# Tile order of the pair products on the tensor engine, and leaving out the zero blocks of the within-tile ("half") steps

A Trainium2 kernel in raw Bass, reviewed for correctness before it was run.

## The reference

~~~python
import numpy as np
import jax
import jax.numpy as jnp
def _softmax(x, axis=-1):
    return jax.nn.softmax(x, axis=axis)
def _gelu(x):
    return jax.nn.gelu(x, approximate=True)
def _silu(x):
    return jax.nn.silu(x)
def _sigmoid(x):
    return jax.nn.sigmoid(x)
def _layernorm(x, axis=-1, eps=1e-05):
    m = jnp.mean(x, axis=axis, keepdims=True)
    v = jnp.var(x, axis=axis, keepdims=True)
    return (x - m) / jnp.sqrt(v + eps)
def _scatter_add(tgt, idx, src, axis=0):
    return tgt.at[idx].add(src)
def _segment_sum(src, seg, n):
    return jax.ops.segment_sum(src, seg, n)
kernel_name = 'mk_dlrm_tower_d1_rec_r8_158832'
def setup_inputs(seed: int=0):
    np.random.seed(seed)
    _w = jnp.asarray
    def _rec_inputs():
        import jax
        import jax.numpy as jnp
        _tk = jax.random.key(seed)
        dense_ctx = jax.random.normal(jax.random.fold_in(_tk, 190), (2048, 16), jnp.float32)
        ids = jnp.stack([jax.random.randint(jax.random.fold_in(_tk, 200 + f), (2048,), 0, v, jnp.int32) for f, v in enumerate([125000, 1000, 12500, 1000, 125000, 1250, 125000, 1250, 1000, 1000, 1000, 1000, 1000, 1000, 1000, 1250, 1250, 12500, 1000, 1000, 1250, 1000, 1000, 1250, 12500, 12500, 12500, 1250, 1000, 1000, 12500, 1250, 12500, 1250, 1250, 1250, 1250, 1250, 1250, 1250])], axis=1)
        tbl_0 = 0.05 * jax.random.normal(jax.random.fold_in(_tk, 500 + 0), (125000, 64), jnp.float32)
        tbl_1 = 0.05 * jax.random.normal(jax.random.fold_in(_tk, 500 + 1), (1000, 64), jnp.float32)
        tbl_2 = 0.05 * jax.random.normal(jax.random.fold_in(_tk, 500 + 2), (12500, 64), jnp.float32)
        tbl_3 = 0.05 * jax.random.normal(jax.random.fold_in(_tk, 500 + 3), (1000, 64), jnp.float32)
        tbl_4 = 0.05 * jax.random.normal(jax.random.fold_in(_tk, 500 + 4), (125000, 64), jnp.float32)
        tbl_5 = 0.05 * jax.random.normal(jax.random.fold_in(_tk, 500 + 5), (1250, 64), jnp.float32)
        tbl_6 = 0.05 * jax.random.normal(jax.random.fold_in(_tk, 500 + 6), (125000, 64), jnp.float32)
        tbl_7 = 0.05 * jax.random.normal(jax.random.fold_in(_tk, 500 + 7), (1250, 64), jnp.float32)
        tbl_8 = 0.05 * jax.random.normal(jax.random.fold_in(_tk, 500 + 8), (1000, 64), jnp.float32)
        tbl_9 = 0.05 * jax.random.normal(jax.random.fold_in(_tk, 500 + 9), (1000, 64), jnp.float32)
        tbl_10 = 0.05 * jax.random.normal(jax.random.fold_in(_tk, 500 + 10), (1000, 64), jnp.float32)
        tbl_11 = 0.05 * jax.random.normal(jax.random.fold_in(_tk, 500 + 11), (1000, 64), jnp.float32)
        tbl_12 = 0.05 * jax.random.normal(jax.random.fold_in(_tk, 500 + 12), (1000, 64), jnp.float32)
        tbl_13 = 0.05 * jax.random.normal(jax.random.fold_in(_tk, 500 + 13), (1000, 64), jnp.float32)
        tbl_14 = 0.05 * jax.random.normal(jax.random.fold_in(_tk, 500 + 14), (1000, 64), jnp.float32)
        tbl_15 = 0.05 * jax.random.normal(jax.random.fold_in(_tk, 500 + 15), (1250, 64), jnp.float32)
        tbl_16 = 0.05 * jax.random.normal(jax.random.fold_in(_tk, 500 + 16), (1250, 64), jnp.float32)
        tbl_17 = 0.05 * jax.random.normal(jax.random.fold_in(_tk, 500 + 17), (12500, 64), jnp.float32)
        tbl_18 = 0.05 * jax.random.normal(jax.random.fold_in(_tk, 500 + 18), (1000, 64), jnp.float32)
        tbl_19 = 0.05 * jax.random.normal(jax.random.fold_in(_tk, 500 + 19), (1000, 64), jnp.float32)
        tbl_20 = 0.05 * jax.random.normal(jax.random.fold_in(_tk, 500 + 20), (1250, 64), jnp.float32)
        tbl_21 = 0.05 * jax.random.normal(jax.random.fold_in(_tk, 500 + 21), (1000, 64), jnp.float32)
        tbl_22 = 0.05 * jax.random.normal(jax.random.fold_in(_tk, 500 + 22), (1000, 64), jnp.float32)
        tbl_23 = 0.05 * jax.random.normal(jax.random.fold_in(_tk, 500 + 23), (1250, 64), jnp.float32)
        tbl_24 = 0.05 * jax.random.normal(jax.random.fold_in(_tk, 500 + 24), (12500, 64), jnp.float32)
        tbl_25 = 0.05 * jax.random.normal(jax.random.fold_in(_tk, 500 + 25), (12500, 64), jnp.float32)
        tbl_26 = 0.05 * jax.random.normal(jax.random.fold_in(_tk, 500 + 26), (12500, 64), jnp.float32)
        tbl_27 = 0.05 * jax.random.normal(jax.random.fold_in(_tk, 500 + 27), (1250, 64), jnp.float32)
        tbl_28 = 0.05 * jax.random.normal(jax.random.fold_in(_tk, 500 + 28), (1000, 64), jnp.float32)
        tbl_29 = 0.05 * jax.random.normal(jax.random.fold_in(_tk, 500 + 29), (1000, 64), jnp.float32)
        tbl_30 = 0.05 * jax.random.normal(jax.random.fold_in(_tk, 500 + 30), (12500, 64), jnp.float32)
        tbl_31 = 0.05 * jax.random.normal(jax.random.fold_in(_tk, 500 + 31), (1250, 64), jnp.float32)
        tbl_32 = 0.05 * jax.random.normal(jax.random.fold_in(_tk, 500 + 32), (12500, 64), jnp.float32)
        tbl_33 = 0.05 * jax.random.normal(jax.random.fold_in(_tk, 500 + 33), (1250, 64), jnp.float32)
        tbl_34 = 0.05 * jax.random.normal(jax.random.fold_in(_tk, 500 + 34), (1250, 64), jnp.float32)
        tbl_35 = 0.05 * jax.random.normal(jax.random.fold_in(_tk, 500 + 35), (1250, 64), jnp.float32)
        tbl_36 = 0.05 * jax.random.normal(jax.random.fold_in(_tk, 500 + 36), (1250, 64), jnp.float32)
        tbl_37 = 0.05 * jax.random.normal(jax.random.fold_in(_tk, 500 + 37), (1250, 64), jnp.float32)
        tbl_38 = 0.05 * jax.random.normal(jax.random.fold_in(_tk, 500 + 38), (1250, 64), jnp.float32)
        tbl_39 = 0.05 * jax.random.normal(jax.random.fold_in(_tk, 500 + 39), (1250, 64), jnp.float32)
        _rk = jax.random.fold_in(_tk, 7)
        W_top1 = 0.0354441 * jax.random.normal(jax.random.fold_in(_tk, 801), (796, 512), jnp.float32)
        W_top2 = 0.0441942 * jax.random.normal(jax.random.fold_in(_tk, 802), (512, 256), jnp.float32)
        W_top3 = 0.0625 * jax.random.normal(jax.random.fold_in(_tk, 803), (256, 1), jnp.float32)
        b_top1 = jnp.zeros((512,), jnp.float32)
        b_top2 = jnp.zeros((256,), jnp.float32)
        return (dense_ctx, ids, tbl_0, tbl_1, tbl_2, tbl_3, tbl_4, tbl_5, tbl_6, tbl_7, tbl_8, tbl_9, tbl_10, tbl_11, tbl_12, tbl_13, tbl_14, tbl_15, tbl_16, tbl_17, tbl_18, tbl_19, tbl_20, tbl_21, tbl_22, tbl_23, tbl_24, tbl_25, tbl_26, tbl_27, tbl_28, tbl_29, tbl_30, tbl_31, tbl_32, tbl_33, tbl_34, tbl_35, tbl_36, tbl_37, tbl_38, tbl_39, W_top1, b_top1, W_top2, b_top2, W_top3)
    dense_ctx, ids, tbl_0, tbl_1, tbl_2, tbl_3, tbl_4, tbl_5, tbl_6, tbl_7, tbl_8, tbl_9, tbl_10, tbl_11, tbl_12, tbl_13, tbl_14, tbl_15, tbl_16, tbl_17, tbl_18, tbl_19, tbl_20, tbl_21, tbl_22, tbl_23, tbl_24, tbl_25, tbl_26, tbl_27, tbl_28, tbl_29, tbl_30, tbl_31, tbl_32, tbl_33, tbl_34, tbl_35, tbl_36, tbl_37, tbl_38, tbl_39, W_top1, b_top1, W_top2, b_top2, W_top3 = _rec_inputs()
    def _L0_rec_setup():
        import jax, jax.numpy as jnp
        import numpy as np
        def _pair_indices(num_fields):
            i_idx, j_idx = np.triu_indices(num_fields, k=1)
            return (jnp.asarray(i_idx), jnp.asarray(j_idx))
        key = jax.random.key(seed)
        k1, k2 = jax.random.split(key)
        B, F, D = (256, 40, 64)
        P = F * (F - 1) // 2
        x = jax.random.normal(k1, (B, F, D), dtype=jnp.float32)
        W = jax.random.normal(k2, (P, D, D), dtype=jnp.float32) * (1.0 / np.sqrt(D))
        return {'x': x, 'W': W}
    _L0_rec_all = _L0_rec_setup()
    _L0_rec_in = {k: v for k, v in _L0_rec_all.items() if k in ('W',)}
    del _L0_rec_all
    return {'dense_ctx': dense_ctx, 'ids': ids, 'tbl_0': tbl_0, 'tbl_1': tbl_1, 'tbl_2': tbl_2, 'tbl_3': tbl_3, 'tbl_4': tbl_4, 'tbl_5': tbl_5, 'tbl_6': tbl_6, 'tbl_7': tbl_7, 'tbl_8': tbl_8, 'tbl_9': tbl_9, 'tbl_10': tbl_10, 'tbl_11': tbl_11, 'tbl_12': tbl_12, 'tbl_13': tbl_13, 'tbl_14': tbl_14, 'tbl_15': tbl_15, 'tbl_16': tbl_16, 'tbl_17': tbl_17, 'tbl_18': tbl_18, 'tbl_19': tbl_19, 'tbl_20': tbl_20, 'tbl_21': tbl_21, 'tbl_22': tbl_22, 'tbl_23': tbl_23, 'tbl_24': tbl_24, 'tbl_25': tbl_25, 'tbl_26': tbl_26, 'tbl_27': tbl_27, 'tbl_28': tbl_28, 'tbl_29': tbl_29, 'tbl_30': tbl_30, 'tbl_31': tbl_31, 'tbl_32': tbl_32, 'tbl_33': tbl_33, 'tbl_34': tbl_34, 'tbl_35': tbl_35, 'tbl_36': tbl_36, 'tbl_37': tbl_37, 'tbl_38': tbl_38, 'tbl_39': tbl_39, 'W_top1': W_top1, 'b_top1': b_top1, 'W_top2': W_top2, 'b_top2': b_top2, 'W_top3': W_top3, 'L0_rec_W': _L0_rec_in['W']}
def reference(dense_ctx, ids, tbl_0, tbl_1, tbl_2, tbl_3, tbl_4, tbl_5, tbl_6, tbl_7, tbl_8, tbl_9, tbl_10, tbl_11, tbl_12, tbl_13, tbl_14, tbl_15, tbl_16, tbl_17, tbl_18, tbl_19, tbl_20, tbl_21, tbl_22, tbl_23, tbl_24, tbl_25, tbl_26, tbl_27, tbl_28, tbl_29, tbl_30, tbl_31, tbl_32, tbl_33, tbl_34, tbl_35, tbl_36, tbl_37, tbl_38, tbl_39, W_top1, b_top1, W_top2, b_top2, W_top3, L0_rec_W):
    import jax
    import jax.numpy as jnp
    def _L0_rec_ref(x, W):
        import jax, jax.numpy as jnp
        import numpy as np
        def _pair_indices(num_fields):
            i_idx, j_idx = np.triu_indices(num_fields, k=1)
            return (jnp.asarray(i_idx), jnp.asarray(j_idx))
        B, F, D = x.shape
        i_idx, j_idx = _pair_indices(F)
        vi = x[:, i_idx, :]
        vj = x[:, j_idx, :]
        viW = jnp.einsum('bpd,pde->bpe', vi, W)
        out = jnp.einsum('bpe,bpe->bp', viW, vj)
        return out
    e = jnp.stack([tbl_0[ids[:, 0]], tbl_1[ids[:, 1]], tbl_2[ids[:, 2]], tbl_3[ids[:, 3]], tbl_4[ids[:, 4]], tbl_5[ids[:, 5]], tbl_6[ids[:, 6]], tbl_7[ids[:, 7]], tbl_8[ids[:, 8]], tbl_9[ids[:, 9]], tbl_10[ids[:, 10]], tbl_11[ids[:, 11]], tbl_12[ids[:, 12]], tbl_13[ids[:, 13]], tbl_14[ids[:, 14]], tbl_15[ids[:, 15]], tbl_16[ids[:, 16]], tbl_17[ids[:, 17]], tbl_18[ids[:, 18]], tbl_19[ids[:, 19]], tbl_20[ids[:, 20]], tbl_21[ids[:, 21]], tbl_22[ids[:, 22]], tbl_23[ids[:, 23]], tbl_24[ids[:, 24]], tbl_25[ids[:, 25]], tbl_26[ids[:, 26]], tbl_27[ids[:, 27]], tbl_28[ids[:, 28]], tbl_29[ids[:, 29]], tbl_30[ids[:, 30]], tbl_31[ids[:, 31]], tbl_32[ids[:, 32]], tbl_33[ids[:, 33]], tbl_34[ids[:, 34]], tbl_35[ids[:, 35]], tbl_36[ids[:, 36]], tbl_37[ids[:, 37]], tbl_38[ids[:, 38]], tbl_39[ids[:, 39]]], axis=1)
    z = _L0_rec_ref(e, L0_rec_W)
    z = z.reshape(z.shape[0], -1)
    h = jnp.concatenate([z, dense_ctx], axis=1)
    h = jnp.maximum(h @ W_top1 + b_top1, 0.0)
    h = jnp.maximum(h @ W_top2 + b_top2, 0.0)
    y = h @ W_top3
    return y
_drawn_inputs = setup_inputs
def setup_inputs(seed=0):
    import zlib
    import numpy as np
    out = dict(_drawn_inputs(seed))
    spreads = {'b_top1': (0.0, 0.1), 'b_top2': (0.0, 0.1)}
    factors = {}
    for name, (base, spread) in spreads.items():
        noise = np.random.default_rng([zlib.crc32(name.encode()), seed]).standard_normal(out[name].shape)
        drawn = base * np.exp(spread * noise) if base else spread * noise
        out[name] = jnp.asarray(drawn.astype(out[name].dtype))
    for name, factor in factors.items():
        out[name] = (out[name] * factor).astype(out[name].dtype)
    return out
~~~

## The kernel before

This version passed the check below.

~~~python
import concourse.bass as bass
from concourse import mybir
from contextlib import ExitStack
import itertools
BATCH, FIELDS, DIM = 2048, 40, 64
PAIRS = FIELDS * (FIELDS - 1) // 2
DENSE, H1, H2 = 16, 512, 256
P = 128
CB = 512
CHUNKS = BATCH // CB
SUB = CB // P
T = FIELDS // 2
FT = 4
FF = 2 * FT
ROW_TILES = list(range(FT, T))
ROW_EVERY = 1.6
ROW_RING = 3
REDUCE_LAG = 3
VECTOR_EVERY = 5
TILE = 32
TILES = P // TILE
SUMB = 2
PRING = 7
LAG = 4
UBUF = 3
GRING = 4
SLOT = 5
WRING = 7
Z_FIRST = (0, 66, 130)
ZTWO = 2
TSTEPS = T // 2
M1, M2 = H1 // P, H2 // P
TOP_GROUPS = M1 + M2 + 1
TOP_EVERY = 6
TRANSPOSE_LEAD = 2
LANDING = 9
FIELD_STEPS = 3.8
FIRST_PART = 48
SECOND_CHUNK = 140
def pair(i, j):
    return i * FIELDS - i * (i + 1) // 2 + (j - i - 1)
def make_steps():
    columns, present = [], {}
    for t in range(T):
        present[t] = len(columns)
        columns += [("col", k, t) for k in range(FT if t in ROW_TILES else 0, t)]
        if t % 4 == 3:
            columns += [("half", t - 3), ("half", t - 1)]
    rows = [("row", t, s) for t in ROW_TILES for s in range(SUB)]
    steps, units, n_units = [], [], 0
    row_units = {}
    next_row = 0
    for m in range(len(columns) + 1):
        while rows and (m == len(columns) or
                        m >= max(present[rows[0][1]], next_row)):
            step = rows.pop(0)
            next_row = max(m, next_row) + ROW_EVERY
            if step[1] not in row_units:
                n_units += -n_units % (WRING * SLOT) if n_units % (WRING * SLOT) > WRING * SLOT - FT else 0
                row_units[step[1]] = n_units
                n_units += FT
            steps.append(step)
            units.append([row_units[step[1]]])
        if m < len(columns):
            steps.append(columns[m])
            units.append([n_units])
            n_units += 1
    n_units += -n_units % SLOT
    return columns, steps, units, n_units
COLUMN_STEPS, WHOLE, WHOLE_UNITS, N_UNITS = make_steps()
WSLOTS = N_UNITS // SLOT
assert WSLOTS * SLOT == N_UNITS
def make_first():
    steps, units = [], []
    for q in range(PARTS):
        held = None
        for step, unit in zip(WHOLE, WHOLE_UNITS):
            if step[0] == "row":
                if step[2] % PARTS == 0:
                    steps.append(("row", step[1], q * SUB // PARTS + step[2] // PARTS))
                    units.append(unit)
            elif held is None:
                held = step, unit
            else:
                steps.append(("two", held[0], step, q))
                units.append(held[1] + unit)
                held = None
        assert held is None
    return steps, units
PARTS = 2
FIRST, FIRST_UNITS = make_first()
N = len(WHOLE)
assert len(FIRST) == N
STEPS = [FIRST] + [WHOLE] * (CHUNKS - 1)
UNITS = [FIRST_UNITS] + [WHOLE_UNITS] * (CHUNKS - 1)
COLUMNS = [[n for n, s in enumerate(steps) if s[0] != "row"] for steps in STEPS]
ROWS = [[n for n, s in enumerate(steps) if s[0] == "row"] for steps in STEPS]
N_COLUMNS = len(COLUMN_STEPS)
assert all(len(x) == N_COLUMNS for x in COLUMNS)
GROUPS = len(Z_FIRST)
LAST_GROUP = GROUPS - 1
LAST_BLOCK = 2 * LAST_GROUP
ROW_BLOCK = LAST_BLOCK + 1
ROW_BLOCKS = len(ROW_TILES) * 2 * FF // P
ZG = ROW_BLOCK + ROW_BLOCKS
DENSE_ROW = 112
LASTK = DENSE_ROW + DENSE
H2_BLOCK = 2
def parts(c):
    return range(PARTS) if c == 0 else range(1)
def samples(c, q):
    width = CB // len(parts(c))
    return slice(q * width, (q + 1) * width)
def blocks_of(c, q):
    count = SUB // len(parts(c))
    return range(q * count, (q + 1) * count)
def part_of(c, n):
    return n * len(parts(c)) // N
def stream(c, q):
    return q if c == 0 else PARTS - 1 + c
STREAMS = stream(CHUNKS - 1, 0) + 1
def slots_of(c, n):
    width = FT if STEPS[c][n][0] == "row" else 1
    return sorted({x // SLOT for u in UNITS[c][n] for x in (u, u + width - 1)})
for n in ROWS[-1]:
    assert WHOLE_UNITS[n][0] // (WRING * SLOT) == (WHOLE_UNITS[n][0] + FT - 1) // (WRING * SLOT)
SLOT_DONE = {}
for c in range(CHUNKS):
    for n in range(N):
        for s in slots_of(c, n):
            SLOT_DONE[stream(c, part_of(c, n)), s] = c * N + n
def w_load(p, s):
    return p * -(-(WSLOTS - s % WRING) // WRING) + s // WRING + 1
def w_before(p, s):
    return (p, s - WRING) if s >= WRING else (p - 1, max(x for x in range(WSLOTS) if x % WRING == s))
def group_at(m):
    return max(g for g in range(GROUPS) if Z_FIRST[g] <= m)
def make_places():
    out, count = [], [0] * GROUPS
    for m, step in enumerate(COLUMN_STEPS):
        g = group_at(m)
        sums = []
        for halves in (((0, 1), (1, 0)),) if step[0] == "half" else (((0, 0), (0, 1)), ((1, 0), (1, 1))):
            k = count[g]
            count[g] += 1
            for h, e in halves:
                if g < LAST_GROUP:
                    sums.append((h, e, e, k % TILES, k // TILES))
                else:
                    sums.append((h, e, 0, 2 * e + k % 2, k // 2))
        out.append(sums)
    assert max(count[:LAST_GROUP]) <= P and TILE * 3 + (count[-1] + 1) // 2 <= DENSE_ROW
    return out
PLACES = make_places()
Z_LAST = {}
for m, sums in enumerate(PLACES):
    for h, e, bank, cg, r in sums:
        Z_LAST[group_at(m), bank, cg] = m, h, e
def make_batches():
    out = []
    for c in range(CHUNKS):
        width = len(parts(c))
        batches = []
        for q in parts(c):
            for g in range(GROUPS):
                end = Z_FIRST[g + 1] if g < LAST_GROUP else N_COLUMNS
                for m in range(Z_FIRST[g], end, SUMB * width):
                    batches.append((q, g, range(m, min(m + SUMB * width, end))))
        out.append(batches)
    return out
BATCHES = make_batches()
SUMS_BEFORE = [sum(len(BATCHES[x]) for x in range(c)) for c in range(CHUNKS)]
def last_product(c, j):
    q, _, columns = BATCHES[c][j]
    return (q * N_COLUMNS + columns[-1]) // len(parts(c))
PRODUCT_SUMMED = {}
for c in range(CHUNKS):
    for j in range(len(BATCHES[c])):
        for x in range(last_product(c, j - 1) + 1 if j else 0, last_product(c, j) + 1):
            PRODUCT_SUMMED[c * N_COLUMNS + x] = SUMS_BEFORE[c] + j + 1
Z_GROUPS = {}
for c in range(CHUNKS):
    for j, (q, g, _) in enumerate(BATCHES[c]):
        Z_GROUPS[c, g, q] = j
Z_ORDER = list(Z_GROUPS)
TOPS = [(1, m, ZG) for m in range(M1)] + [(2, m, M1) for m in range(M2)] + [(3, 0, M2)]
assert len(TOPS) == TOP_GROUPS
def tiles_used(step):
    if step[0] == "two":
        return tiles_used(step[1]) + tiles_used(step[2])
    return [step[1], step[2]] if step[0] == "col" else [step[1]] if step[0] == "row" else [step[1], step[1] + 1]
def make_needs():
    needs = {}
    for c in range(CHUNKS):
        for n, s in enumerate(STEPS[c]):
            for t in tiles_used(s):
                needs.setdefault((c, part_of(c, n), t // 2), n)
    return needs
NEEDS = make_needs()
def make_reducers():
    on_scalar, on_vector = [], []
    for c in range(CHUNKS):
        for r, n in enumerate(ROWS[c]):
            (on_vector if r % VECTOR_EVERY == VECTOR_EVERY - 1 else on_scalar).append(c * N + n)
    return on_scalar, on_vector
ON_SCALAR, ON_VECTOR = make_reducers()
def reduced_in(c, which):
    return sum(x < (c + 1) * N for x in which)
def issue_step(c, q, f):
    if c == 0 and q == 0:
        return 0
    i, j = f // 4, f % 4
    here = NEEDS[c, q, i]
    before = NEEDS[c, q, i - 1] if i else here - 4
    in_time = c * N + before + j * (here - before) / 4 - 14
    steady = SECOND_CHUNK + FIELD_STEPS * ((c - 1) * FIELDS + f) if c else FIRST_PART + FIELD_STEPS / PARTS * f
    return max(1, int(min(in_time, steady)))
TRANSPOSES = [(c, i, q) for c in range(CHUNKS) for q in parts(c) for i in range(TSTEPS)]
TURN_OF = {x: n for n, x in enumerate(TRANSPOSES)}
def make_gathers():
    order, rings, counts = [], {}, {}
    filled = {}
    for c in range(CHUNKS):
        for q in parts(c):
            for t in range(T):
                place = ("first", t)
                if t >= FT:
                    rings[c, q, t] = len(rings)
                    place = ("ring", rings[c, q, t] % GRING)
                filled[place] = filled.get(place, 0) + 2 * len(blocks_of(c, q))
                counts[c, q, t] = filled[place]
                order.append((c, q, t))
    return order, rings, counts
GATHERS, RING_USE, GATHERED = make_gathers()
RING_ORDER = list(RING_USE)
def make_order():
    out = []
    transposes = []
    for c, i, q in TRANSPOSES:
        need = c * N + NEEDS[c, q, i]
        if c == 0 and q == 0:
            at = max(need - TRANSPOSE_LEAD, 0)
        else:
            issued = issue_step(c, q, 4 * i + 3)
            at = max(min(need - TRANSPOSE_LEAD, issued + LANDING), c * N - N + 1)
            assert at >= issued
        transposes.append((at, c, i, q))
    sums = [(c, j) for c in range(CHUNKS) for j in range(len(BATCHES[c]))]
    tops = []
    reduces, turns = [], []
    def add_sum():
        at, j = sums.pop(0)
        out.append(("sum", at, j))
        q, g, _ = BATCHES[at][j]
        if Z_GROUPS[at, g, q] == j:
            out.append(("copy z", at, g, q))
        return at, j
    for c in range(CHUNKS):
        for n in range(N):
            while transposes and transposes[0][0] <= c * N + n:
                out.append(("transpose",) + transposes.pop(0)[1:])
            out.append(("pairs", c, n))
            if n in ROWS[c]:
                reduces.append((c * N + n + REDUCE_LAG, c, n))
            while reduces and reduces[0][0] <= c * N + n:
                _, at, r = reduces.pop(0)
                out.append(("reduce", at, r))
                if r == ROWS[at][-1]:
                    turns.append((c * N + n + LAG, at))
            while turns and turns[0][0] <= c * N + n:
                out.append(("turn", turns.pop(0)[1]))
            while sums and sums[0][0] * N + COLUMNS[sums[0][0]][last_product(*sums[0])] + LAG <= c * N + n:
                at, j = add_sum()
                if j == len(BATCHES[at]) - 1:
                    tops = [("top", at, group) for group in range(TOP_GROUPS)]
                elif tops and j % TOP_EVERY == 0:
                    out.append(tops.pop(0))
    for _, at, r in reduces:
        out.append(("reduce", at, r))
        if r == ROWS[at][-1]:
            turns.append((0, at))
    for _, c in turns:
        out.append(("turn", c))
    while sums:
        add_sum()
    out += [("top", CHUNKS - 1, group) for group in range(TOP_GROUPS)]
    return out
ORDER = make_order()
USES = [o for o in ORDER if o[0] in ("pairs", "transpose", "turn", "top")]
BUFFER = {o: i % UBUF for i, o in enumerate(USES)}
BEFORE = {o: USES[i - UBUF] if i >= UBUF else None for i, o in enumerate(USES)}
Z_COPIES = [o[1:] if o[0] == "copy z" else (o[1], ROW_BLOCK, 0) for o in ORDER if o[0] in ("copy z", "turn")]
Z_COPY = {x: i + 1 for i, x in enumerate(Z_COPIES)}
def pair_tower(nc, ids, tables, w_pairs, dense, w1, b1, w2, b2, w3, y):
    f32 = mybir.dt.float32
    i32, u32 = mybir.dt.int32, mybir.dt.uint32
    ALU = mybir.AluOpType
    ACT = mybir.ActivationFunctionType
    ctx = ExitStack()
    with ctx:
        def sb(name, shape, dt=f32):
            return ctx.enter_context(nc.sbuf_tensor(name, shape, dt))
        def sem(name):
            return ctx.enter_context(nc.semaphore(name))
        weights = sb("weights", [P, WRING * SLOT * P])
        index = sb("index", [P, CHUNKS * SUB * FIELDS], i32)
        first_fields = sb("first_fields", [P, 2, SUB, FF * DIM])
        gathered = sb("gathered", [P, GRING, SUB, P])
        emb = sb("emb", [P, 2 * T, CB])
        prod = sb("prod", [P, PRING, 2, CB])
        row_prod = sb("row_prod", [P, ROW_RING, 2, FF * DIM])
        row_prod_v = sb("row_prod_v", [P, 2, FF * DIM])
        row_sums = sb("row_sums", [P, SUB, ROW_BLOCKS * P])
        z = sb("z", [P, ZG + ZTWO, CB])
        h1 = sb("h1", [P, M1, CB])
        h2 = z[:, H2_BLOCK:H2_BLOCK + M2, :]
        ysb = h1[0:1, 0, :]
        w12s = sb("w12s", [P, 2, ZG, P])
        w3s = sb("w3s", [P, M2])
        b1s = sb("b1s", [P, M1])
        b2s = sb("b2s", [P, M2])
        ident = sb("ident", [P, P])
        band = sb("band", [P, 2 * TILE - 1])
        u = ctx.enter_context(nc.psum_tensor("u", [P, UBUF, 2, CB], f32))
        zacc = ctx.enter_context(nc.psum_tensor("zacc", [P, 2, CB], f32))
        index_loaded = sem("index_loaded")
        small_loaded = sem("small_loaded")
        w12_loaded = [sem(f"w12_loaded{i}") for i in (0, 1)]
        dense_loaded = sem("dense_loaded")
        ident_made = sem("ident_made")
        band_made = sem("band_made")
        w_loaded = [sem(f"w_loaded{i}") for i in range(WRING)]
        first_gathered = [sem(f"first_gathered{t}") for t in range(FT)]
        rows_gathered = [sem(f"rows_gathered{i}") for i in range(GRING)]
        rows_transposed = sem("rows_transposed")
        emb_ready = sem("emb_ready")
        rows_reduced = sem("rows_reduced")
        rows_reduced_v = sem("rows_reduced_v")
        rows_turned = sem("rows_turned")
        u_ready = sem("u_ready")
        prod_ready = sem("prod_ready")
        sums_done = sem("sums_done")
        z_copied = sem("z_copied")
        top_ready = sem("top_ready")
        top_copied = sem("top_copied")
        out_stored = sem("out_stored")
        block = ctx.enter_context(nc.Block())
        def z_blocks(c, q, count=1):
            first = q + (ZG * (c % 2) if q < ZTWO else 0)
            return z[:, first:first + count, :]
        @block.sync
        def _(sp):
            for p in range(STREAMS):
                for s in range(WSLOTS):
                    if p or s >= WRING:
                        sp.wait_ge(u_ready, SLOT_DONE[w_before(p, s)] + 1)
                    at = s % WRING * SLOT * P
                    sp.dma_start(weights[:, at:at + SLOT * P], w_pairs[s, :, :]).then_inc(w_loaded[s % WRING], 16)
        @block.gpsimd
        def _(pool):
            pool.dma_start(index[:, :], ids).then_inc(index_loaded, 16)
            pool.memset(ident[:, :], 0.0).then_inc(ident_made, 1)
            pool.wait_ge(ident_made, 1)
            pool.affine_select(out=ident[:, :], in_=ident[:, :], compare_op=ALU.not_equal, fill=1.0, base=0,
                               pattern=[[-1, P]], channel_multiplier=1).then_inc(ident_made, 1)
            pool.wait_ge(index_loaded, 16)
            for c, q, t in GATHERS:
                if t < FT:
                    if c >= 2 and t == 0:
                        pool.wait_ge(prod_ready, (c - 2) * N + ROWS[c - 2][-1] + 1)
                    if c >= 2:
                        pool.wait_ge(rows_transposed, TURN_OF[c - 2, t // 2, len(parts(c - 2)) - 1] + 1)
                elif RING_USE[c, q, t] >= GRING:
                    at, part, tile = RING_ORDER[RING_USE[c, q, t] - GRING]
                    pool.wait_ge(rows_transposed, TURN_OF[at, tile // 2, part] + 1)
                for e in (0, 1):
                    if issue_step(c, q, 2 * t + e):
                        pool.wait_ge(prod_ready, issue_step(c, q, 2 * t + e))
                    for s in blocks_of(c, q):
                        col = (c * SUB + s) * FIELDS + 2 * t + e
                        if t < FT:
                            to = first_fields[:, c % 2, s, t * P + e * DIM:t * P + (e + 1) * DIM]
                            done = first_gathered[t]
                        else:
                            to = gathered[:, RING_USE[c, q, t] % GRING, s, e * DIM:(e + 1) * DIM]
                            done = rows_gathered[RING_USE[c, q, t] % GRING]
                        pool.indirect_dma_start(
                            out=to, out_offset=None, in_=tables[2 * t + e],
                            in_offset=bass.IndirectOffsetOnAxis(ap=index[:, col:col + 1].bitcast(u32), axis=0),
                        ).then_inc(done, 16)
        @block.scalar
        def _(act):
            act.dma_start(w3s[:, :], w3).then_inc(small_loaded, 16)
            act.dma_start(b1s[:, :], b1).then_inc(small_loaded, 16)
            act.dma_start(b2s[:, :], b2).then_inc(small_loaded, 16)
            def load_w12(b):
                if b % (M1 + M2) < M1:
                    act.dma_start(w12s[:, b % 2, :, :], w1[:, b % (M1 + M2), :, :]).then_inc(w12_loaded[b % 2], 16)
                else:
                    act.dma_start(w12s[:, b % 2, 0:M1, :], w2[:, b % (M1 + M2) - M1, :, :]
                                  ).then_inc(w12_loaded[b % 2], 16)
            load_w12(0)
            load_w12(1)
            def copy_emb(c, i, q, o):
                act.wait_ge(rows_transposed, TURN_OF[c, i, q] + 1)
                if c >= 2:
                    act.wait_ge(prod_ready, (c - 1) * N)
                at = samples(c, q)
                nc.scalar.activation(emb[:, c % 2 * T + 2 * i:c % 2 * T + 2 * i + 2, at], u[:, BUFFER[o], :, at],
                                     ACT.Copy).then_inc(emb_ready, 1)
            def copy_z(c, g, q):
                act.wait_ge(sums_done, SUMS_BEFORE[c] + Z_GROUPS[c, g, q] + 1)
                free_z(c, 2 * g)
                at = samples(c, q)
                if g < LAST_GROUP:
                    ins = nc.scalar.activation(z_blocks(c, 2 * g, 2)[:, :, at], zacc[:, :, at], ACT.Copy)
                else:
                    ins = nc.scalar.activation(z_blocks(c, LAST_BLOCK)[0:DENSE_ROW, 0, at], zacc[0:DENSE_ROW, 0, at],
                                               ACT.Copy)
                ins.then_inc(z_copied, 1)
                if g == LAST_GROUP - 1 and q == len(parts(c)) - 1:
                    act.dma_start(z[DENSE_ROW:LASTK, LAST_BLOCK, :], dense[:, c * CB:(c + 1) * CB]
                                  ).then_inc(dense_loaded, 16)
            def free_z(c, q):
                if c and q >= ZTWO:
                    act.wait_ge(top_ready, (c - 1) * TOP_GROUPS +
                                (TOP_GROUPS if H2_BLOCK <= q < H2_BLOCK + M2 else M1))
            def copy_turned(c, o):
                act.wait_ge(rows_turned, c + 1)
                free_z(c, ROW_BLOCK)
                nc.scalar.activation(z[:, ROW_BLOCK:ROW_BLOCK + ROW_BLOCKS, :], u[:, BUFFER[o], :, :], ACT.Copy
                                     ).then_inc(z_copied, 1)
            def reduce_rows(c, n):
                act.wait_ge(prod_ready, c * N + n + 1)
                r = ON_SCALAR.index(c * N + n)
                if c and n == ROWS[c][0]:
                    act.wait_ge(rows_turned, c)
                _, t, s = STEPS[c][n]
                slot = r % ROW_RING
                for h in (0, 1):
                    for f in range(FF):
                        q = (2 * ROW_TILES.index(t) + h) * FF + f
                        x = row_prod[:, slot, h, f * DIM:(f + 1) * DIM]
                        last = nc.scalar.activation(x, x, ACT.Copy, accum_out=row_sums[:, s, q:q + 1])
                last.then_inc(rows_reduced, 1)
            def copy_top(c, group, o):
                layer, m, _ = TOPS[group]
                acc = u[:, BUFFER[o], 0, :]
                act.wait_ge(top_ready, c * TOP_GROUPS + group + 1)
                if layer == 1:
                    if m == 0:
                        act.wait_ge(small_loaded, 3 * 16)
                        if c:
                            act.wait_ge(out_stored, c * 16)
                    ins = nc.scalar.activation(h1[:, m, :], acc, ACT.Relu, bias=b1s[:, m:m + 1])
                elif layer == 2:
                    ins = nc.scalar.activation(h2[:, m, :], acc, ACT.Relu, bias=b2s[:, m:m + 1])
                else:
                    ins = nc.scalar.activation(ysb, acc[0:1, :], ACT.Copy)
                ins.then_inc(top_copied, 1)
                if group < M1 + M2 and c * (M1 + M2) + group + 2 < CHUNKS * (M1 + M2):
                    load_w12(c * (M1 + M2) + group + 2)
                if layer == 3:
                    act.wait_ge(top_copied, (c + 1) * TOP_GROUPS)
                    act.dma_start(y[:, c * CB:(c + 1) * CB], ysb).then_inc(out_stored, 16)
            for o in ORDER:
                if o[0] == "transpose":
                    copy_emb(o[1], o[2], o[3], o)
                elif o[0] == "copy z":
                    copy_z(o[1], o[2], o[3])
                elif o[0] == "reduce" and o[1] * N + o[2] in ON_SCALAR:
                    reduce_rows(o[1], o[2])
                elif o[0] == "turn":
                    copy_turned(o[1], o)
                elif o[0] == "top":
                    copy_top(o[1], o[2], o)
            act.wait_ge(out_stored, CHUNKS * 16)
        @block.vector
        def _(dve):
            dve.memset(band[:, :], 0.0).then_inc(band_made, 1)
            dve.wait_ge(band_made, 1)
            dve.memset(band[:, TILE - 1:TILE], 1.0).then_inc(band_made, 1)
            def multiply(c, n, o):
                step = STEPS[c][n]
                products = u[:, BUFFER[o], :, :]
                base = c % 2 * T
                q = part_of(c, n)
                dve.wait_ge(u_ready, c * N + n + 1)
                if step[0] == "row":
                    s = step[2]
                    x = first_fields[:, c % 2, s:s + 1, :].broadcast_to([P, 2, FF * DIM])
                    if c * N + n in ON_VECTOR:
                        r = ON_VECTOR.index(c * N + n)
                        result = row_prod_v[:, :, :]
                        if r:
                            dve.wait_ge(rows_reduced_v, r)
                    else:
                        r = ON_SCALAR.index(c * N + n)
                        result = row_prod[:, r % ROW_RING, :, :]
                        if r >= ROW_RING:
                            dve.wait_ge(rows_reduced, r - ROW_RING + 1)
                    if n == min(x for x in ROWS[c] if part_of(c, x) == q):
                        for t in range(FT):
                            dve.wait_ge(first_gathered[t], GATHERED[c, q, t] * 16)
                    nc.vector.tensor_tensor(result, products, x, ALU.mult).then_inc(prod_ready, 1)
                    return
                m = COLUMNS[c].index(n)
                if c or m >= PRING:
                    dve.wait_ge(sums_done, PRODUCT_SUMMED[c * N_COLUMNS + m - PRING])
                dve.wait_ge(emb_ready, TURN_OF[c, max(tiles_used(step)) // 2, q] + 1)
                result = prod[:, (c * N_COLUMNS + m) % PRING, :, :]
                if step[0] == "half":
                    x = emb[:, base + step[1]:base + step[1] + 2, :]
                elif step[0] == "col":
                    t = base + step[2]
                    x = emb[:, t:t + 1, :].broadcast_to([P, 2, CB])
                else:
                    width = CB // PARTS
                    at = samples(c, q)
                    if step[1][0] == "half":
                        t = base + step[1][1]
                        x = emb[:, t:t + 4, at].rearrange("p (i h) s -> p h i s", h=2)
                        products = products.rearrange("p h (i s) -> p h i s", s=width)
                        result = result.rearrange("p h (i s) -> p h i s", s=width)
                    elif step[1][2] == step[2][2]:
                        t = base + step[1][2]
                        x = emb[:, t:t + 1, at].broadcast_to([P, 4, width])
                        products = products.rearrange("p h (i s) -> p (h i) s", s=width)
                        result = result.rearrange("p h (i s) -> p (h i) s", s=width)
                    else:
                        t, last = base + step[1][2], base + step[2][2]
                        x = emb[:, t:last + 1:last - t, at].unsqueeze(1).broadcast_to([P, 2, 2, width])
                        products = products.rearrange("p h (i s) -> p h i s", s=width)
                        result = result.rearrange("p h (i s) -> p h i s", s=width)
                nc.vector.tensor_tensor(result, products, x, ALU.mult).then_inc(prod_ready, 1)
            def reduce_row(c, n):
                dve.wait_ge(prod_ready, c * N + n + 1)
                if c and c * N + n == min(x for x in ON_VECTOR if x >= c * N):
                    dve.wait_ge(rows_turned, c)
                _, t, s = STEPS[c][n]
                q = 2 * ROW_TILES.index(t) * FF
                nc.vector.tensor_reduce(row_sums[:, s, q:q + 2 * FF], row_prod_v[:, :, :].rearrange("p h (f d) -> p (h f) d", d=DIM),
                                        mybir.AxisListType.X, ALU.add).then_inc(rows_reduced_v, 1)
            for o in ORDER:
                if o[0] == "pairs":
                    multiply(o[1], o[2], o)
                elif o[0] == "reduce" and o[1] * N + o[2] in ON_VECTOR:
                    reduce_row(o[1], o[2])
        @block.tensor
        def _(pe):
            def buffer_free(o):
                last = BEFORE[o]
                if last is None:
                    return
                if last[0] == "pairs":
                    pe.wait_ge(prod_ready, last[1] * N + last[2] + 1)
                elif last[0] == "transpose":
                    pe.wait_ge(emb_ready, TURN_OF[last[1:]] + 1)
                elif last[0] == "turn":
                    pe.wait_ge(z_copied, Z_COPY[last[1], ROW_BLOCK, 0])
                else:
                    pe.wait_ge(top_copied, last[1] * TOP_GROUPS + last[2] + 1)
            def transpose_step(c, i, q, b):
                for h in (0, 1):
                    t = 2 * i + h
                    if t < FT:
                        pe.wait_ge(first_gathered[t], GATHERED[c, q, t] * 16)
                    else:
                        ring = RING_USE[c, q, t] % GRING
                        pe.wait_ge(rows_gathered[ring], GATHERED[c, q, t] * 16)
                    for s in blocks_of(c, q):
                        x = first_fields[:, c % 2, s, t * P:(t + 1) * P] if t < FT else gathered[:, ring, s, :]
                        last = nc.tensor.transpose(u[:, b, h, s * P:(s + 1) * P], x, ident[:, :])
                last.then_inc(rows_transposed, 1)
            seen = set()
            def pair_step(c, n, b):
                step = STEPS[c][n]
                q = part_of(c, n)
                p = stream(c, q)
                for s in slots_of(c, n):
                    if (p, s) not in seen:
                        seen.add((p, s))
                        pe.wait_ge(w_loaded[s % WRING], w_load(p, s) * 16)
                base = c % 2 * T
                t = max(tiles_used(step))
                if (c, q, "tile", t // 2) not in seen:
                    seen.add((c, q, "tile", t // 2))
                    pe.wait_ge(emb_ready, TURN_OF[c, t // 2, q] + 1)
                columns = step[1:3] if step[0] == "two" else [step]
                for i, (part, unit) in enumerate(zip(columns, UNITS[c][n])):
                    w = unit % (WRING * SLOT) * P
                    to = samples(c, i) if step[0] == "two" else slice(0, CB)
                    for h, g in itertools.product((0, 1), range(TILES)):
                        half = slice(h * DIM, (h + 1) * DIM)
                        of = slice(g * TILE, (g + 1) * TILE)
                        if step[0] == "row":
                            first = step[2] * P + g * TILE
                            last = nc.tensor.matmul(u[of, b, h, to], emb[half, base + t, first:first + TILE],
                                                    weights[half, w:w + FT * P], start=True, stop=True)
                        else:
                            x = emb[half, base + part[1] + (h if part[0] == "half" else 0), samples(c, q)]
                            last = nc.tensor.matmul(u[of, b, h, to], weights[half, w + g * TILE:w + (g + 1) * TILE], x,
                                                    start=True, stop=True)
                last.then_inc(u_ready, 1)
            def sum_step(c, j):
                q, g, columns = BATCHES[c][j]
                pe.wait_ge(prod_ready, c * N + COLUMNS[c][last_product(c, j)] + 1)
                before = Z_ORDER.index((c, g, q)) - 1
                if before >= 0 and (j == 0 or BATCHES[c][j - 1][:2] != (q, g)):
                    pe.wait_ge(z_copied, Z_COPY[Z_ORDER[before]])
                for m in columns:
                    x, i = divmod(q * N_COLUMNS + m, len(parts(c)))
                    for h, e, bank, cg, r in PLACES[m]:
                        half = slice(e * DIM, (e + 1) * DIM)
                        last = nc.tensor.matmul(zacc[TILE * cg:TILE * cg + TILE, bank, samples(c, q)],
                                                band[half, TILE - 1 - r:2 * TILE - 1 - r],
                                                prod[half, (c * N_COLUMNS + x) % PRING, h, samples(c, i)],
                                                start=(r == 0), stop=Z_LAST[g, bank, cg] == (m, h, e))
                last.then_inc(sums_done, 1)
            def turn_rows(c, b):
                pe.wait_ge(rows_reduced, reduced_in(c, ON_SCALAR))
                pe.wait_ge(rows_reduced_v, reduced_in(c, ON_VECTOR))
                for g in range(ROW_BLOCKS):
                    for s in range(SUB):
                        last = nc.tensor.transpose(u[:, b, g, s * P:(s + 1) * P],
                                                   row_sums[:, s, g * P:(g + 1) * P], ident[:, :])
                last.then_inc(rows_turned, 1)
            def top_group(c, group, b):
                layer, m, count = TOPS[group]
                acc = u[:, b, 0, :]
                if layer == 2 and m == 0:
                    pe.wait_ge(top_copied, c * TOP_GROUPS + M1)
                elif layer == 3:
                    pe.wait_ge(small_loaded, 3 * 16)
                    pe.wait_ge(top_copied, c * TOP_GROUPS + M1 + M2)
                if layer < 3:
                    x = c * (M1 + M2) + group
                    pe.wait_ge(w12_loaded[x % 2], (x // 2 + 1) * 16)
                for q in range(count):
                    if layer == 1:
                        if m == 0:
                            pe.wait_ge(z_copied, Z_COPY[(c, ROW_BLOCK, 0) if q >= ROW_BLOCK else
                                                        (c, q // 2, len(parts(c)) - 1)])
                            if q == LAST_BLOCK:
                                pe.wait_ge(dense_loaded, (c + 1) * 16)
                        rows = LASTK if q == LAST_BLOCK else P
                        last = nc.tensor.matmul(acc, w12s[0:rows, m % 2, q, :], z_blocks(c, q)[0:rows, 0, :],
                                                start=(q == 0), stop=(q == count - 1))
                    elif layer == 2:
                        last = nc.tensor.matmul(acc, w12s[:, (M1 + m) % 2, q, :], h1[:, q, :],
                                                start=(q == 0), stop=(q == count - 1))
                    else:
                        last = nc.tensor.matmul(acc[0:1, :], w3s[:, q:q + 1], h2[:, q, :],
                                                start=(q == 0), stop=(q == count - 1))
                last.then_inc(top_ready, 1)
            pe.wait_ge(ident_made, 2)
            pe.wait_ge(band_made, 2)
            for o in ORDER:
                if o[0] in ("pairs", "transpose", "turn", "top"):
                    buffer_free(o)
                if o[0] == "pairs":
                    pair_step(o[1], o[2], BUFFER[o])
                elif o[0] == "transpose":
                    transpose_step(o[1], o[2], o[3], BUFFER[o])
                elif o[0] == "sum":
                    sum_step(o[1], o[2])
                elif o[0] == "turn":
                    turn_rows(o[1], BUFFER[o])
                elif o[0] == "top":
                    top_group(o[1], o[2], BUFFER[o])
def z_rows():
    out = []
    for m, s in enumerate(COLUMN_STEPS):
        for h, e, bank, cg, r in PLACES[m]:
            row = (2 * group_at(m) + bank) * P + TILE * cg + r
            if s[0] == "half":
                t = s[1] + h
                out.append((row, pair(2 * t, 2 * t + 1)))
            else:
                out.append((row, pair(2 * s[1] + h, 2 * s[2] + e)))
    for r, t in enumerate(ROW_TILES):
        for h in (0, 1):
            out += [(ROW_BLOCK * P + r * 2 * FF + h * FF + f, pair(f, 2 * t + h)) for f in range(FF)]
    assert sorted(p for _, p in out) == list(range(PAIRS))
    return out
def kernel(**inputs):
    import numpy as np
    import concourse.bacc as bacc
    from concourse.bass_utils import run_bass_kernel_spmd
    nc = bacc.Bacc("TRN2", target_bir_lowering=False, num_devices=1)
    arrays = {}
    def given(name, a):
        a = np.ascontiguousarray(a)
        arrays[name] = a
        return nc.dram_tensor(name, a.shape, mybir.dt.from_np(a.dtype), kind="ExternalInput").ap()
    ids = np.asarray(inputs["ids"])
    ids = given("ids", ids.reshape(CHUNKS * SUB, P, FIELDS).transpose(1, 0, 2).reshape(P, -1))
    tables = [given(f"tbl_{f}", np.asarray(inputs[f"tbl_{f}"])) for f in range(FIELDS)]
    w = np.asarray(inputs["L0_rec_W"])
    w_pairs = np.zeros((2, DIM, N_UNITS, P), w.dtype)
    for n, step in enumerate(WHOLE):
        at = WHOLE_UNITS[n][0]
        for h in (0, 1):
            if step[0] == "half":
                t = step[1] + h
                own = w[pair(2 * t, 2 * t + 1)]
                if h == 0:
                    w_pairs[0, :, at, DIM:] = own
                else:
                    w_pairs[1, :, at, :DIM] = own.T
            elif step[0] == "col":
                for e in (0, 1):
                    w_pairs[h, :, at, e * DIM:(e + 1) * DIM] = w[pair(2 * step[1] + h, 2 * step[2] + e)]
            else:
                for f in range(FF):
                    w_pairs[h, :, at + f // 2, f % 2 * DIM:(f % 2 + 1) * DIM] = w[pair(f, 2 * step[1] + h)].T
    w_pairs = given("w_pairs", w_pairs.reshape(P, WSLOTS, SLOT * P).transpose(1, 0, 2))
    top1 = np.asarray(inputs["W_top1"])
    w1 = np.zeros((ZG * P, H1), top1.dtype)
    for row, p in z_rows():
        w1[row] = top1[p]
    w1[LAST_BLOCK * P + DENSE_ROW:LAST_BLOCK * P + LASTK] = top1[PAIRS:]
    w1 = given("w_top1", w1.reshape(ZG, P, M1, P).transpose(1, 2, 0, 3))
    w2 = given("w_top2", np.asarray(inputs["W_top2"]).reshape(M1, P, M2, P).transpose(1, 2, 0, 3))
    w3 = given("w_top3", np.asarray(inputs["W_top3"]).reshape(M2, P).T)
    b1 = given("b_top1", np.asarray(inputs["b_top1"]).reshape(M1, P).T)
    b2 = given("b_top2", np.asarray(inputs["b_top2"]).reshape(M2, P).T)
    dense = given("dense", np.asarray(inputs["dense_ctx"]).T)
    y = nc.dram_tensor("y", (BATCH, 1), mybir.dt.float32, kind="ExternalOutput").ap()
    pair_tower(nc, ids, tables, w_pairs, dense, w1, b1, w2, b2, w3, y.rearrange("b o -> o b"))
    r = run_bass_kernel_spmd(nc, [arrays], core_ids=[0])
    return r.results[0]["y"]
~~~

## The change

The pair step issues its 64-row by 32-column matmuls in an order that alternates row halves with opposite column halves, so that neighbouring matmuls occupy different parts of the array and can overlap. For "half" steps, where one field of a tile meets the other field of the same tile, half of the stationary columns are zero. Those matmuls are skipped, because the later band sums read only the other blocks. The step drops from eight tile matmuls to four per column set, and the result does not change.

~~~diff
--- before.py
+++ after.py
@@ -18,8 +18,9 @@
 REDUCE_LAG = 3
 VECTOR_EVERY = 5
 TILE = 32
 TILES = P // TILE
+TILE_ORDER = [(0, 0), (0, 1), (1, 2), (1, 3), (0, 2), (0, 3), (1, 0), (1, 1)]
 SUMB = 2
 PRING = 7
 LAG = 4
 UBUF = 3
@@ -589,9 +590,11 @@
                 columns = step[1:3] if step[0] == "two" else [step]
                 for i, (part, unit) in enumerate(zip(columns, UNITS[c][n])):
                     w = unit % (WRING * SLOT) * P
                     to = samples(c, i) if step[0] == "two" else slice(0, CB)
-                    for h, g in itertools.product((0, 1), range(TILES)):
+                    for h, g in TILE_ORDER:
+                        if part[0] == "half" and (h == 0) == (g < TILES // 2):
+                            continue
                         half = slice(h * DIM, (h + 1) * DIM)
                         of = slice(g * TILE, (g + 1) * TILE)
                         if step[0] == "row":
                             first = step[2] * P + g * TILE
~~~

## The check

The check is the build for the chip, then a run in the instruction-level simulator with its race detector on. The run must end, and the outputs must be finite and agree with the reference within bounds. The ways it can end:

A. it passes
B. a data race: two accesses to the same memory (SBUF, PSUM or DRAM) that nothing orders, a PSUM bank conflict among them
C. a semaphore race: a wait that different increments can meet, or an increment or clear that is not ordered with a wait and can change what the wait sees
D. deadlock or hang: instructions wait on each other for ever, whether the build finds the cycle, the simulator stops, or the run times out
E. NaN or inf turns up in an output or on the way
F. wrong values: finite, but they differ from the reference by more than the check allows
G. a read of memory that was never written or still holds another tile's data, or an access out of bounds
H. the build refuses the kernel: no space, an operand or instruction that the hardware rules do not allow, or a check of the builder such as low-precision accumulation
I. the chip stops the program with an error

## The review, before the run

**Which blocks are skipped.** For a half step, `(h == 0) == (g < TILES // 2)` skips (0,0), (0,1), (1,2) and (1,3). It keeps (0,2), (0,3), (1,0) and (1,1). The host packs `w_pairs[0, :, at, DIM:] = own` and `w_pairs[1, :, at, :DIM] = own.T`, so the skipped blocks are exactly the zero ones.

**Who reads the results.** `make_places` gives a half step `((0, 1), (1, 0))`. `sum_step` therefore reads `prod[64:128, slot, 0]` and `prod[0:64, slot, 1]`, and both come from kept blocks. Stale data in the other quarters cannot reach `zacc`, so wrong values are unlikely.

**Order and semaphores.** `TILE_ORDER` holds all eight (h, g) pairs once. Its last entry (1,1) is kept in a half step, so `last.then_inc(u_ready, 1)` still sits on the last matmul issued, once per step. By the Trainium skill's "TensorE: Matmul & The Clock Gate", matmuls complete in program order, so one increment covers the step. All counts are unchanged.

**PSUM banks.** `u` is `[P, UBUF, 2, CB]` in fp32, so each (b, h) is one 2 KiB bank. Row half h writes only bank h, so two row tiles never share a bank and quadrant. Each matmul is its own start/stop group, so cleared written-bits cost nothing. The `zacc` groups are untouched.

**Buffer reuse.** `buffer_free` still waits for the previous reader of the buffer. The stale bytes were written by earlier PE instructions, ordered before `u_ready`. No new race appears.

**Reads of bytes no longer written.** This place deserves the least trust. `multiply` still takes `products = u[:, BUFFER[o], :, :]`, which is all 128 partitions, both banks and 512 columns. A half step now writes only half of that. The rest must already hold finite data from an earlier use of the same buffer.

The first half step is in chunk 0. The columns begin (0,1), (0,2), (1,2), (0,3), (1,3), (2,3), half 0, half 2. `make_first` pairs them, so n = 0, 1, 2 are column steps and n = 3 is `("two", half 0, half 2, 0)`. Next come row (4,0) at n = 4 and the step with (4,5) and (4,6) at n = 5.

The needs for part 0 are therefore i=0 at 0, i=1 at 0, i=2 at 4 and i=3 at 5. With `TRANSPOSE_LEAD = 2` the transposes are placed at 0, 0, 2 and 3. `USES` begins as follows:

- T0 takes buffer 0.
- T1 takes buffer 1.
- pairs 0 takes buffer 2.
- pairs 1 takes buffer 0.
- T2 takes buffer 1.
- pairs 2 takes buffer 2.
- T3 takes buffer 0.
- pairs 3, the half step, takes buffer 1.

Buffer 1 has so far seen only T1 and T2. `transpose_step` loops over `blocks_of(c, q)`, which for chunk 0, part 0 is `range(0, 2)`. Each transpose therefore writes only columns 0 to 255 of each bank. No pair step has filled this buffer yet.

Pairs 3 writes both column halves, but only partitions 64–127 of bank 0 and 0–63 of bank 1. So `u[0:64, 1, 0, 256:512]` and `u[64:128, 1, 1, 256:512]` have never been written when the vector engine reads them. The simulator fills such memory with NaN, so the `tensor_tensor` multiply reads NaN and writes NaN into `prod` slot 3.

In the old code the zero-weight matmuls wrote zeros there. Full pair steps then fill buffers soon after, so this is the only exposed place. The NaN quarters are not read by `sum_step`, so `y` itself would be finite. The failure depends on the simulator checking what an instruction reads or produces, and the check may name it as NaN or as an unwritten read.

**Other paths.** In chunk 0 the half–half `two` rearrange is unchanged. Weight slots, `w_load` counts and `seen` are outside the changed loop. Shapes and dtypes of the kept matmuls are as before.

Chances: A 0.12, B 0.03, C 0.01, D 0.01, E 0.45, F 0.02, G 0.34, H 0.01, I 0.01.

Forecast: E

## The result

The version read memory that it had not written, or went out of bounds.

~~~text
RuntimeError: Attempt to read data for psum tensor u (id: 1) accessed memory that's partially uninitialized
~~~

## The repair

A later version passed the same check. Against the failing version:

~~~diff
--- before.py
+++ after.py
@@ -478,8 +478,9 @@
             act.wait_ge(out_stored, CHUNKS * 16)
         @block.vector
         def _(dve):
+            dve.memset(u[:, :, :, :], 0.0).then_inc(band_made, 1)
             dve.memset(band[:, :], 0.0).then_inc(band_made, 1)
-            dve.wait_ge(band_made, 1)
+            dve.wait_ge(band_made, 2)
             dve.memset(band[:, TILE - 1:TILE], 1.0).then_inc(band_made, 1)
             def multiply(c, n, o):
                 step = STEPS[c][n]
@@ -657,7 +658,7 @@
                                                 start=(q == 0), stop=(q == count - 1))
                 last.then_inc(top_ready, 1)
             pe.wait_ge(ident_made, 2)
-            pe.wait_ge(band_made, 2)
+            pe.wait_ge(band_made, 3)
             for o in ORDER:
                 if o[0] in ("pairs", "transpose", "turn", "top"):
                     buffer_free(o)
~~~

## Which parts matter

Each of these was run through the same check:

- only the part of the repair at lines 481 to 482 (from `dve.memset(band[:, :], 0.0).then_inc(band_made, 1)`) of the failing version: passed the check
- only the part of the repair at lines 660 to 660 (from `pe.wait_ge(band_made, 2)`) of the failing version: deadlocked ("DeadlockException: Deadlock detected! / simulate(): machine quiescent with 18 timeline(s) still parked — deadlock: /   core 0 I-2638: parked on SemWait { wait: SyncWait { sync_type: semaphore, id: 122, ant_name: Some("rows_transposed"), wait_mode: sem_ge_imm, wait_value: Some(1), wait_reg: None }, receive_overhead_ns: 8 }")

## Why

**The fault.** The changed loop skips four of the eight tile matmuls of a half step: `if part[0] == "half" and (h == 0) == (g < TILES // 2): continue`. It keeps only partitions 64–127 of bank 0 and partitions 0–63 of bank 1. The reader was not narrowed to match. `multiply` still takes `products = u[:, BUFFER[o], :, :]`, which is every partition, both banks and all 512 columns. Half of that read must now be covered by an older write to the same buffer.

**The first half step has no such older write.** The columns begin (0,1), (0,2), (1,2), (0,3), (1,3), (2,3), half 0, half 2. `make_first` pairs them, so in chunk 0 the step n = 3 is `("two", half 0, half 2, 0)`. The needs of part 0 put transposes i = 0 and 1 before n = 0, i = 2 before n = 2, and i = 3 before n = 3. The first eight entries of `USES` are T0, T1, pairs 0, pairs 1, T2, pairs 2, T3, pairs 3. Modulo `UBUF = 3` their buffers are 0, 1, 2, 0, 1, 2, 0, 1.

Buffer 1 has therefore held only T1 and T2. For chunk 0, part 0, `blocks_of` is `range(0, 2)`, so those transposes write columns 0–255 only. After pairs 3, two regions have never been written:
- `u[0:64, 1, 0, 256:512]`
- `u[64:128, 1, 1, 256:512]`

The multiply reads both, and the tool reports psum tensor u as "partially uninitialized". Before the change, the zero-weight matmuls wrote zeros into these quarters. The message names no instruction, so this place comes from the count. Earlier reads fit their writes: `copy_emb` reads only `samples(c, q)`, and pairs 0 to 2 fill both column halves. By the same count, pairs 6 is a full column step on buffer 1 and comes before the next half step, n = 9.

**The repair.** The line that removes the fault is `dve.memset(u[:, :, :, :], 0.0).then_inc(band_made, 1)`. It writes all three buffers once. The vector part (lines 481 to 482) passed alone, with the tensor engine still at `pe.wait_ge(band_made, 2)`. On that path the first two increments come from the memset of `u` and the memset of `band` to 0.0. The vector engine waits for 2 before it issues the third. A tensor wait for 2 therefore orders the clearing of `u` before the first transpose.

The change to `pe.wait_ge(band_made, 3)` is not needed for the check. It restores the wait for the memset of the ones column in `band`. Without it, that memset precedes the first `sum_step` only through `prod_ready`, which later vector instructions raise; the race detector accepted this.

Alone, the wait for 3 deadlocks. The tensor engine stands at it before its `ORDER` loop, while the vector engine has only two `band_made` increments to give. No transpose is issued, so the wait for `rows_transposed` at 1, which matches the first `copy_emb`, never ends.

**Cure or silence.** The read is now of defined bytes, so the fault the tool named is gone. The vector engine still multiplies quarters that nobody uses, because `make_places` gives a half step `((0, 1), (1, 0))` only. Reading just the kept quarters would also remove the fault (not run). Whether the failing version's `y` would have matched had the read been allowed was not run.

## On a chip

Probably no harm: by the Trainium skill's page "PSUM — Partial Sum Buffer", a kernel starts with whatever the previous kernel on that core left there, so the read would return old bytes. By the code, their products land in quarters of `prod` that `sum_step` does not read for a half step, and the slot is fully overwritten at its next use. This was not run on a chip.

## The review in hindsight

The review named the cause and chose another letter. It counted `USES` down to pairs 3 on buffer 1, and saw that T1 and T2 fill only columns 0 to 255. From that it listed the exact two regions that `multiply` reads unwritten. Setting the written blocks against the full read `products = u[:, BUFFER[o], :, :]` decided it.

The step that went wrong is "so the `tensor_tensor` multiply reads NaN and writes NaN into `prod` slot 3". It assumed that the read is let through and that the fault shows first in the result. In the order of events the read of never-written bytes of `u` comes before any product exists, so a check on the read would speak first. The code cannot show which check the simulator applies; the review did say it "may name it as NaN or as an unwritten read" and gave G 0.34.

Its claims that the unread quarters cannot reach `zacc` and that the increments are unchanged agree with the code.

## What to carry to other kernels

When matmuls are left out because their results are not used, compare the bytes still written with the bytes the next engine still reads, not only with the bytes that matter to the output. For a rotating buffer, list its earliest uses and the columns each one fills; a partial first use, such as a half-width transpose, leaves holes that later uses hide. If a memset is added to a semaphore that others already wait on, recount every wait: a wait raised without its increment deadlocked here.
